# A change to a kernel

A Trainium2 kernel in Tile. Each change is traced through the code before it is run; then its result is given, and at the end why.

## The inputs

The reference program's inputs, by name, type and shape:

~~~text
L0_attn_x: float32 [8, 512, 128]
L0_attn_W_q: float32 [128, 128]
L0_attn_b_q: float32 [128]
L0_attn_W_k: float32 [128, 128]
L0_attn_b_k: float32 [128]
L0_attn_W_v: float32 [128, 128]
L0_attn_b_v: float32 [128]
L0_attn_W_o: float32 [128, 128]
L0_attn_b_o: float32 [128]
L0_attn_rel_k_table: float32 [5, 8]
L0_attn_rel_v_table: float32 [5, 8]
L0_ffn_Wqkv: float32 [6, 128, 3072]
L0_ffn_q_scale: float32 [6, 64]
L0_ffn_k_scale: float32 [6, 64]
L0_ffn_Wo: float32 [6, 1024, 128]
L0_ffn_ln_g: float32 [6, 128]
L0_ffn_ln_b: float32 [6, 128]
L0_ffn_W1: float32 [6, 128, 682]
L0_ffn_b1: float32 [6, 682]
L0_ffn_W2: float32 [6, 341, 128]
L0_ffn_b2: float32 [6, 128]
~~~

## The kernel

This version passes the check below.

~~~python
import math
from contextlib import ExitStack
import numpy as np
import concourse.bass as bass
import concourse.tile as tile
from concourse import mybir
from concourse._compat import with_exitstack
from concourse.masks import make_identity
F32 = mybir.dt.float32
F32R = mybir.dt.float32r
BF16 = mybir.dt.bfloat16
I32 = mybir.dt.int32
AF = mybir.ActivationFunctionType
ALU = mybir.AluOpType
AX = mybir.AxisListType
PSUM = bass.MemoryType.PSUM
P = 128
B, S, E = 8, 512, 128
NT = S // P
NEG = -1.0e30
AH, AD = 16, 8
VW = AH * (AD + 1) + 32 - (AD + 1)
INV = 1.0 / math.sqrt(AD)
PSA = (2, 3, 2)
GROUPS = (((0, 1, 2, 3),), ((0, 1), (2, 3)), ((0,), (1,), (2,), (3,)), ((0,), (1,), (2,), (3,)))
RING = 5
LAG = 4
READY = 13
ENG = dict(ou="A", qs="P", ks="P", mask="P", p6=9)
EARLY = ((6 * 44, 8, 9), (8 * 44 + 9, 2, 9))
DEPTH = 6
H, D = 16, 64
INNER = H * D
W = 32
ORDERS = (
    "p0 p1 v0 f s0 w2 + p2 f p3 q0 f f q1 s1 w2 k0 v1 w1 a0 r a1 w1 k1 v2 v3",
    "p0 s0 w2 p1 p2 v0 q0 f p3 f + f q1 s1 w2 k0 v1 w1 a0 r a1 w1 k1 v2 v3 f",
    "p0 p1 s0 w2 v0 v1 f p2 q0 q1 p3 s1 w2 k0 w1 + a0 r a1 w1 k1 v2 v3",
    "p0 p1 s0 w2 v0 f p2 q0 + q1 p3 v1 s1 w2 k0 w1 a0 r a1 w1 k1 v2 v3",
)
AHEAD = {17 - t: ("table", (t,)) for t in range(NT)}
AHEAD |= {28 - 3 * c: ("projection", (c,)) for c in range(4)}
PSB = (2, 6)
VAR = {'Z': '', 'N': '', 'C': '0', 'D': 0, 'hl': 'P', 'xl': 'P', 'fl': 'P', 'v': 'AAAA', 'q': 'AA', 'k': 'AA', 'pr': 'P', 'R5': 0, 'lo2': 'V'}
NW = P // W
QK_SCALE = 8.0
DFF = int(E * 4 * 2 / 3)
FCH = [(c, min(P, DFF - c)) for c in range(0, DFF, P)]
LN_EPS = 1e-5
LATE = ((slice(0, E // 2), 0), (slice(E // 2, E), 1))
RSQRT = float(0x5F3759DF)
def rsqrt(nc, y, x, t, s=None):
    v = nc.vector
    v.tensor_scalar(y.bitcast(I32), x.bitcast(I32), -0.5, RSQRT, ALU.mult, ALU.add)
    v.tensor_mul(t, x, y)
    v.tensor_mul(t, t, y)
    if s is None:
        v.scalar_tensor_tensor(t, t, -10 / 3, t, ALU.add, ALU.mult)
    else:
        v.tensor_scalar_add(s, t, -10 / 3)
        v.tensor_mul(t, t, s)
    v.scalar_tensor_tensor(y, t, 5.0, y, ALU.add, ALU.mult)
    v.tensor_mul(t, x, y)
    v.scalar_tensor_tensor(t, t, -0.5 * (3 / 8) ** 3, y, ALU.mult, ALU.mult)
    v.scalar_tensor_tensor(y, t, 1.5 * (3 / 8), y, ALU.add, ALU.mult)
@with_exitstack
def kernel_body(ctx: ExitStack, tc: tile.TileContext, i: dict, out: bass.AP):
    nc = tc.nc
    const = ctx.enter_context(tc.tile_pool(name="const", bufs=1))
    state = ctx.enter_context(tc.tile_pool(name="state", bufs=1))
    ident = const.tile([P, P], F32, name="ident")
    make_identity(nc, ident)
    ident_b = const.tile([P, P], BF16, name="ident_b")
    nc.vector.tensor_copy(ident_b, ident)
    xt = state.tile([P, B, S + 1], F32, name="xt")
    nc.vector.memset(xt[:, :, 0:1], 0.0)
    spare = {}
    layers = local_layers(tc, i, ident, ident_b, xt, out, spare)
    rel_attention(tc, i, ident, ident_b, xt, out, layers, spare)
    for _ in layers:
        pass
@with_exitstack
def rel_attention(ctx: ExitStack, tc, i, ident, ident_b, xt, out, layers, spare):
    nc = tc.nc
    next(layers)
    cp = ctx.enter_context(tc.tile_pool(name="a_const", bufs=1))
    p2 = ctx.enter_context(tc.tile_pool(name="a_p2", bufs=2))
    p6 = ctx.enter_context(tc.tile_pool(name="a_p6", bufs=ENG["p6"]))
    p9 = ctx.enter_context(tc.tile_pool(name="a_p9", bufs=9))
    ps_e = ctx.enter_context(tc.tile_pool(name="a_e", bufs=PSA[1], space=PSUM))
    ps_t = ctx.enter_context(tc.tile_pool(name="a_t", bufs=PSA[2], space=PSUM))
    ps_o = ctx.enter_context(tc.tile_pool(name="a_o", bufs=1, space=PSUM))
    spare["pool"] = ps_t
    before = ExitStack()
    bp = before.enter_context(tc.tile_pool(name="a_before", bufs=2, side="right"))
    ps_s = before.enter_context(tc.tile_pool(name="a_s", bufs=PSA[0], space=PSUM, side="right"))
    work = {}
    def rows(x, b):
        return x[b].rearrange("(t p) e -> p t e", p=P)
    def fetch(b):
        x = bp.tile([P, NT, E], F32, name="a_x", bufs=1)
        nc.sync.dma_start(out=x, in_=rows(i["x"], b))
        work[b] = {"x": x, "own": [], "v": [], "kv": [], "q": [], "p": {}}
    def fetch_again(b):
        x = work[b]["x"] = p2.tile([P, NT, E], F32, name="a_res", bufs=1)
        nc.sync.dma_start(out=x, in_=rows(i["x"], b))
        nc.gpsimd.tensor_add(x, x, bias["o"].unsqueeze(1).to_broadcast([P, NT, E]))
    fetch(0)
    weights = cp.tile([P, 4 * E], F32, name="a_weights")
    nc.scalar.dma_start(out=weights, in_=i["a_weights"])
    wqkv, wo = weights[:, : 3 * E], weights[:, 3 * E :]
    given = p2.tile([P, 4 * E + 6 * AD], F32, name="a_biases", tag="a_held", bufs=1)
    nc.sync.dma_start(out=given, in_=i["a_biases"].partition_broadcast(P))
    bias = {n: given[:, k * E : (k + 1) * E] for k, n in enumerate("qkvo")}
    for k, n in enumerate(("k0", "k1", "k2", "v0", "v1", "v2")):
        bias[n] = bp.tile([P, E], F32, name=f"a_bias_{n}", bufs=1)
        nc.gpsimd.tensor_add(
            bias[n].rearrange("p (h d) -> p h d", d=AD),
            bias[n[0]].rearrange("p (h d) -> p h d", d=AD),
            given[:, 4 * E + k * AD : 4 * E + (k + 1) * AD]
            .unsqueeze(1)
            .to_broadcast([P, AH, AD]),
        )
    masks = p2.tile([P, 2 * (P + 1) + 1], F32, name="a_masks", tag="a_res", bufs=1)
    nc.scalar.dma_start(out=masks, in_=i["a_masks"])
    mask_b = bp.tile([P, P + 1], BF16, name="a_mask_b", bufs=1)
    nc.gpsimd.tensor_copy(mask_b, masks[:, : P + 1])
    mask = bp.tile([P, S], F32, name="a_mask", bufs=1)
    nc.gpsimd.memset(mask, 0.0)
    nc.gpsimd.tensor_copy(mask[:, S - P - 1 :], masks[:, : P + 1])
    first = cp.tile([P, 1], F32, name="a_first")
    nc.gpsimd.tensor_copy(first, masks[:, 2 * (P + 1) :])
    kept = [n % RING for n in range(B * NT - 2, B * NT)]
    qz = [
        (cp if n in kept else bp).tile([P, 4, 4, P], F32R, name=f"a_qz{n}", bufs=1)
        for n in range(RING)
    ]
    kTs = [
        (cp if n == (B - 1) % 2 else bp).tile([P, 4, S], F32R, name=f"a_kT{n}", bufs=1)
        for n in range(2)
    ]
    qs, ks = [], []
    for n in range(2):
        t = bp.tile([P, AH, 32], F32, name=f"a_qs{n}", bufs=1)
        nc.gpsimd.memset(t[:, :, 3 * AD :], 0.0)
        qs.append(t)
    for n in range(2):
        t = bp.tile([P, AH, 32], F32, name=f"a_ks{n}", bufs=1)
        nc.gpsimd.memset(t[:, :, 3 * AD :], 0.0)
        nc.gpsimd.memset(t[:, :, 3 * AD : 3 * AD + 2], 1.0)
        ks.append(t)
    vs = [cp.tile([P, NT, VW], F32, name=f"a_v{n}") for n in range(2)]
    for n in "qo":
        kept = cp.tile([P, E], F32, name=f"a_bias_{n}")
        nc.gpsimd.tensor_copy(kept, bias[n])
        bias[n] = kept
    xT = bp.tile([P, S + 1], F32, name="a_xT", bufs=1)
    nc.gpsimd.memset(xT[:, 0:1], 0.0)
    zero = bp.tile([P, 1], F32, name="a_zero", bufs=1)
    nc.gpsimd.memset(zero, 0.0)
    def clear(n):
        for g in range(4):
            rows_of_g = qz[n][:, g].rearrange("p j q -> p (j q)")
            if n:
                nc.scalar.copy(rows_of_g, zero.to_broadcast([P, S]))
            else:
                nc.vector.memset(rows_of_g.bitcast(F32), 0.0)
    def clear_values():
        for v in vs:
            nc.gpsimd.memset(v, 0.0)
            nc.gpsimd.memset(v[:, :, AD : AH * (AD + 1) : AD + 1], 1.0)
    def of_head(v, t):
        return v[:, t, : AH * (AD + 1)].rearrange("p (h d) -> p h d", d=AD + 1)[:, :, 0:AD]
    def heads(t):
        return t.rearrange("p (h d) -> p h d", d=AD)
    def wide(t):
        return t.unsqueeze(2).to_broadcast([P, AH, AD])
    def twice(t):
        return heads(t).unsqueeze(2).to_broadcast([P, AH, 2, AD])
    def turn(src):
        tr = ps_t.tile([P, 4, P], F32, name="a_turn_ps", tag="t")
        for g in range(4):
            nc.tensor.transpose(
                tr[:, g, :], src[:, 4 * g : 4 * g + 4, :].rearrange("p h r -> p (h r)"), ident
            )
        return tr
    latest = {}
    def norm(b):
        x = work[b]["x"]
        bn = bp.tile([P, NT, 6], F32, name="a_bn")
        mv = bp.tile([P, NT, 2], F32, name="a_mv")
        for t in range(NT):
            stats = nc.vector.bn_stats(bn[:, t, :], x[:, t, :])
            if t == 0 and latest:
                tc.add_manual_dep(
                    stats.ins,
                    latest["maxima"].ins.name,
                    mybir.DependencyInfo(mybir.DependencyClass.NoSync, mybir.DependencyReason.DATA),
                    reason="maxima first",
                )
            nc.vector.bn_aggr(mv[:, t, :], bn[:, t, :])
        var = bp.tile([P, NT], F32, name="a_var")
        nc.vector.tensor_scalar_add(var, mv[:, :, 1], LN_EPS)
        rstd = bp.tile([P, NT], F32, name="a_rstd")
        rsqrt(nc, rstd, var, bp.tile([P, NT], F32, name="a_rt"))
        for t in range(NT):
            nc.vector.tensor_scalar(
                x[:, t, :], x[:, t, :], mv[:, t, 0:1], rstd[:, t : t + 1], ALU.subtract, ALU.mult
            )
    def turn_x(b):
        tr = ps_t.tile([P, NT, P], F32, name="a_xn_ps", tag="t")
        for t in range(NT):
            nc.tensor.transpose(tr[:, t, :], work[b]["x"][:, t, :], ident)
        nc.scalar.copy(xT[:, 1 : S + 1], tr.rearrange("p t q -> p (t q)"))
        for r, c in LATE:
            nc.scalar.copy(xt[r, b, c : c + S], tr[r])
    def project(b, t):
        w = work[b]
        ps = ps_t.tile([P, 3, E], F32, name="a_tok_ps", tag="t")
        nc.tensor.matmul(
            ps.rearrange("p a e -> p (a e)"),
            lhsT=xT[:, 1 + t * P : 1 + (t + 1) * P],
            rhs=wqkv,
            start=True,
            stop=True,
        )
        ps1 = ps_t.tile([P, 2, E], F32, name="a_tok1_ps", tag="t")
        nc.tensor.matmul(
            ps1.rearrange("p a e -> p (a e)"),
            lhsT=xT[:, t * P : (t + 1) * P],
            rhs=wqkv[:, E:],
            start=True,
            stop=True,
        )
        q = bp.tile([P, E], F32, name="a_q")
        nc.vector.tensor_add(q, ps[:, 0, :], bias["q"])
        k0 = bp.tile([P, E], F32, name="a_k0", bufs=1)
        nc.vector.tensor_add(k0, ps[:, 1, :], bias["k0"])
        kv = bp.tile([P, 2, E], F32, name="a_kv", bufs=4)
        nc.scalar.copy(kv, ps[:, 1:3, :])
        kv1 = bp.tile([P, 2, E], F32, name="a_kv1", bufs=4)
        nc.scalar.copy(kv1, ps1)
        w["kv"].append((kv, kv1))
        qr, kr = qs[t % 2], ks[t % 2]
        hi = qr[:, :, 0 : 2 * AD].rearrange("p h (a d) -> p h a d", a=2)
        nc.scalar.copy(hi.bitcast(F32R), twice(q))
        (nc.gpsimd if ENG["qs"]=="P" else nc.vector).tensor_sub(qr[:, :, 2 * AD : 3 * AD].bitcast(F32R), heads(q), qr[:, :, 0:AD])
        hi = kr[:, :, 0 : 4 * AD].rearrange("p h (a d) -> p h a d", a=4)[:, :, 0:3:2, :]
        nc.scalar.copy(hi.bitcast(F32R), twice(k0))
        (nc.gpsimd if ENG["ks"]=="P" else nc.vector).tensor_sub(kr[:, :, AD : 2 * AD].bitcast(F32R), heads(k0), kr[:, :, 0:AD])
        w["q"].append(q)
    def own(b, t):
        w = work[b]
        q, (kv, kv1) = w["q"][t], w["kv"][t]
        k1 = bp.tile([P, E], F32, name="a_k1", tag="a_k1", bufs=1)
        k2 = bp.tile([P, E], F32, name="a_k2", bufs=1)
        nc.gpsimd.tensor_add(k1, kv1[:, 0, :], bias["k1"])
        nc.gpsimd.tensor_add(k2, kv[:, 0, :], bias["k2"])
        s = p9.tile([P, 3, AH], F32, name="a_s", bufs=12)
        nc.gpsimd.tensor_mul(k1, k1, q)
        nc.gpsimd.tensor_mul(k2, k2, q)
        nc.vector.tensor_reduce(s[:, 1, :], heads(k1), AX.X, ALU.add)
        nc.vector.tensor_reduce(s[:, 2, :], heads(k2), AX.X, ALU.add)
        if t == 0:
            nc.vector.tensor_scalar_add(s[:, 1, :], s[:, 1, :], first)
        w["own"].append(s)
    def rows_of(b, t):
        return qz[(NT * b + t) % RING]
    def turn_q(b, t):
        q = bp.tile([P, 4, P], F32, name="a_qT", bufs=1)
        nc.scalar.copy(q.bitcast(F32R), turn(qs[t % 2]))
        for j in range(4):
            r = slice(32 * j, 32 * j + 32)
            nc.sync.dma_start(
                out=rows_of(b, t)[r, :, j, :].bitcast(F32), in_=q[r]
            )
    def turn_k(b, t):
        w = work[b]
        if t == 0:
            w["kT"] = kTs[b % 2]
        nc.scalar.copy(w["kT"][:, :, t * P : (t + 1) * P], turn(ks[t % 2]))
    def maxima(b, t, g):
        w = work[b]
        s = w["own"][t]
        n = (t + 1) * P
        m = {1: 4, 2: 2, 3: 1, 4: 1}[t + 1]
        first_key = max(t * P - 1, 0)
        width = n - first_key
        for j in range(0, 4, m):
            sc = ps_s.tile([P, S], F32, name="a_sc_ps")
            sc = sc[:, : m * n].rearrange("p (a k) -> p a k", a=m)
            if m > 1:
                nc.tensor.matmul(
                    sc[:, :, first_key:],
                    lhsT=ident_b,
                    rhs=mask_b[:, P + 1 - width :].unsqueeze(1).to_broadcast([P, m, width]),
                    start=True,
                    stop=False,
                    skip_group_check=True,
                )
            for a in range(m):
                nc.tensor.matmul(
                    sc[:, a, :],
                    lhsT=rows_of(b, t)[:, g, j + a, :],
                    rhs=w["kT"][:, g, :n],
                    start=m == 1,
                    stop=a == m - 1,
                    skip_group_check=True,
                )
            h = 4 * g + j
            if m > 1:
                latest["maxima"] = nc.vector.reduce_max(s[:, 0, h : h + m], sc, axis=AX.X)
            else:
                latest["maxima"] = nc.vector.tensor_tensor_reduce(
                    out=sc[:, 0, :],
                    in0=sc[:, 0, :],
                    in1=mask[:, S - n :],
                    scale=1.0,
                    scalar=-3.0e38,
                    op0=ALU.add,
                    op1=ALU.max,
                    accum_out=s[:, 0, h : h + 1],
                )
            yield
    def take_off(b, t):
        w = work[b]
        s = w["own"][t]
        nm = bp.tile([P, AH], F32, name="a_nm")
        nc.vector.tensor_reduce(
            nm, s.rearrange("p a h -> p h a"), AX.X, ALU.max, negate=True
        )
        parts = w["parts"] = bp.tile([P, 4, 2, 4], F32, name="a_parts")
        hi, lo = (parts[:, :, n, :].rearrange("p j g -> p g j") for n in range(2))
        of = nm.rearrange("p (g j) -> p g j", j=4)
        nc.vector.tensor_copy(hi.bitcast(F32R), of)
        nc.vector.tensor_sub(lo.bitcast(F32R), of, hi)
        s = s[:, 1:3, :]
        nc.gpsimd.tensor_add(s, s, nm.unsqueeze(1).to_broadcast([P, 2, AH]))
        nc.scalar.activation(s, s, AF.Exp, scale=INV)
    def turn_maxima(b, t):
        tr = ps_t.tile([32, P], F32, name="a_nm_ps", tag="t")
        nc.tensor.transpose(tr, work[b]["parts"].rearrange("p j r g -> p (j r g)"), ident)
        nmT = bp.tile([32, P], F32, name="a_nmT")
        nc.scalar.copy(nmT.bitcast(F32R), tr)
        for j in range(4):
            r = 32 * j + 3 * AD
            nc.sync.dma_start(
                out=rows_of(b, t)[r : r + 2, :, j, :].bitcast(F32),
                in_=nmT[8 * j : 8 * j + 8, :],
            )
    def value(b, t):
        w = work[b]
        kv, kv1 = w["kv"][t]
        nc.gpsimd.tensor_add(of_head(vs[b % 2], t), heads(kv[:, 1, :]), heads(bias["v0"]))
        v = p9.tile([P, E], F32, name="a_vo")
        v1 = bp.tile([P, E], F32, name="a_v1", tag="a_k1", bufs=1)
        s = w["own"][t]
        nc.gpsimd.tensor_add(v, kv1[:, 1, :], bias["v1"])
        nc.gpsimd.tensor_add(v1, kv[:, 1, :], bias["v2"])
        nc.gpsimd.tensor_mul(heads(v), heads(v), wide(s[:, 1, :]))
        nc.gpsimd.tensor_mul(heads(v1), heads(v1), wide(s[:, 2, :]))
        nc.gpsimd.tensor_add(v, v, v1)
        nc.gpsimd.tensor_add(s[:, 0, :], s[:, 1, :], s[:, 2, :])
        w["v"].append(v)
    def exponentials(b, t, g, c):
        w = work[b]
        ps = ps_e.tile([P, 4, P], F32, name="a_st_ps")
        nc.tensor.matmul(
            ps.rearrange("p j q -> p (j q)"),
            lhsT=w["kT"][:, g, c * P : (c + 1) * P],
            rhs=rows_of(b, t)[:, g].rearrange("p j q -> p (j q)"),
            start=True,
            stop=True,
        )
        pr = w["p"][t, g, c] = p6.tile([P, 4, P], F32, name="a_p")
        nc.scalar.activation(pr, ps, AF.Exp, scale=INV)
        n = {t: P, t - 1: 1}.get(c, 0)
        if n:
            nc.gpsimd.affine_select(
                out=pr[:, :, :n],
                in_=pr[:, :, :n],
                pattern=[[0, 4], [1, n]],
                compare_op=ALU.is_ge,
                fill=0.0,
                base=(t - c) * P - 2,
                channel_multiplier=-1,
            )
    def product(b, t, groups):
        w = work[b]
        if groups[0] == 0:
            w["o"] = ps_o.tile([P, 4, P], F32, name="a_o_ps")
        o = w["o"]
        for g in groups:
            for c in range(t + 1):
                pr = w["p"].pop((t, g, c))
                for j in range(4):
                    h = (4 * g + j) * (AD + 1)
                    nc.tensor.matmul(
                        o[32 * j : 32 * j + 32, g, :],
                        lhsT=vs[b % 2][:, c, h : h + 32],
                        rhs=pr[:, j, :],
                        start=c == 0,
                        stop=c == t,
                        skip_group_check=True,
                    )
        if groups[-1] == 3:
            w["sum"] = p2.tile([P, 4, P], F32, name="a_ou")
            nc.scalar.copy(w["sum"], o)
    def join(b, t):
        w = work[b]
        s, v = w["own"][t], w["v"][t]
        tr = ps_t.tile([P, 4, P], F32, name="a_ou_ps", tag="t")
        for g in range(4):
            nc.tensor.transpose(tr[:, g, :], w["sum"][:, g, :], ident)
        got = tr.rearrange("p g (h d) -> p (g h) d", d=32)
        rs = p2.tile([P, AH], F32, name="a_rs")
        nc.vector.tensor_add(rs, got[:, :, AD], s[:, 0, :])
        nc.vector.reciprocal(rs, rs)
        nc.vector.tensor_add(heads(v), got[:, :, 0:AD], heads(v))
        nc.gpsimd.tensor_mul(heads(v), heads(v), wide(rs))
    def turn_joined(b):
        w = work[b]
        tr = ps_t.tile([P, NT, P], F32, name="a_oT_ps", tag="t")
        for t in range(NT):
            nc.tensor.transpose(tr[:, t, :], w["v"][t], ident)
        w["oT"] = p2.tile([P, NT, P], F32, name="a_oT", tag="a_held", bufs=1)
        nc.scalar.copy(w["oT"], tr)
    def give(b):
        w = work.pop(b)
        y = ps_t.tile([P, NT, E], F32, name="a_y_ps", tag="t")
        for t in range(NT):
            nc.tensor.matmul(y[:, t, :], lhsT=w["oT"][:, t, :], rhs=wo, start=True, stop=True)
        x = w["x"]
        nc.vector.tensor_add(x, x, y)
        nc.sync.dma_start(out=rows(out, b), in_=x)
    units = 44
    starts = (0, 4, 12, 28, units)
    due, exps = {}, {}
    def at(u, step, *args):
        due.setdefault(u, []).append((step, args))
    e = 0
    for b in range(B):
        u = units * b
        if b:
            at(u - 40, fetch, b)
        at(u - 34, norm, b)
        at(u - 23, turn_x, b)
        for t in range(NT):
            v = u + starts[t]
            at(v - 19, project, b, t)
            at(v - 13, own, b, t)
            at(v - 12, turn_q, b, t)
            at(v - 9, turn_k, b, t)
            v = u + starts[t + 1]
            at(v - 1, take_off, b, t)
            at(v + 6, turn_maxima, b, t)
            at(v + 7, value, b, t)
            e = max(e, v + READY)
            for groups in GROUPS[t]:
                for g in groups:
                    for c in range(t + 1):
                        exps[e] = b, t, g, c
                        e += 1
                at(e - 1 + LAG, product, b, t, groups)
            at(e + 5, join, b, t)
            if t == 2:
                at(e, fetch_again, b)
        at(e + 8, turn_joined, b)
        at(e + 12, give, b)
    at(units * B + 8, before.close)
    for start, step, count in EARLY:
        for n in range(count):
            at(start + step * n, next, layers)
    for n, u in enumerate((-19, -15, -7, 0, 5)):
        at(u, clear, n)
    at(-8, clear_values)
    def maxima_of(b):
        for t in range(NT):
            for g in range(4):
                yield from maxima(b, t, g)
    maxs = iter(())
    with tc.manual_schedule(engines={nc.tensor.engine}):
        for u in range(min(due), max(due) + 1):
            if u in exps:
                exponentials(*exps[u])
            todo = due.get(u, [])
            for step, args in todo:
                if step is product:
                    step(*args)
            b, k = divmod(u, units)
            if k == 0 and 0 <= b < B:
                maxs = maxima_of(b)
            next(maxs, None)
            for step, args in todo:
                if step is not product:
                    step(*args)
def local_layers(tc, i, ident, ident_b, xt, out, spare):
    with ExitStack() as ctx:
        yield from steps_of_layers(ctx, tc, i, ident, ident_b, xt, out, spare)
def steps_of_layers(ctx, tc, i, ident, ident_b, xt, out, spare):
    nc = tc.nc
    def pool(name, bufs, **kw):
        return ctx.enter_context(tc.tile_pool(name=name, bufs=bufs, reuse_waits="tile", **kw))
    wp = pool("b_w", 2, side="right")
    w1p = pool("b_w1", 1, side="right")
    w3p = pool("b_w3", 3, side="right")
    last = {}
    def eng(c):
        return nc.gpsimd if c == "P" else nc.vector
    def ecopy(c):
        return nc.scalar.copy if c == "A" else nc.vector.tensor_copy
    def in_turn(step):
        ins = step.ins
        if "any" in last:
            tc.add_manual_dep(
                ins,
                last["any"].name,
                mybir.DependencyInfo(mybir.DependencyClass.NoSync, mybir.DependencyReason.DATA),
                reason="one table at a time",
            )
        last["any"] = ins
    def split(hi, lo, x, lo_engine=None):
        nc.scalar.copy(hi, x)
        (lo_engine or nc.vector).tensor_sub(lo, x, hi.bitcast(F32))
    def root_tile(n):
        x = spare["pool"].tile([P, 2, n], F32, name="root_ps", tag=spare.get("tag", "t"))
        return x[:, 0], x[:, 1]
    def product(ps, lhs, rhs):
        (ah, al), (bh, bl) = lhs, rhs
        nc.tensor.matmul(ps, lhsT=ah, rhs=bh, start=True, stop=False)
        nc.tensor.matmul(ps, lhsT=ah, rhs=bl, start=False, stop=False)
        nc.tensor.matmul(ps, lhsT=al, rhs=bh, start=False, stop=True)
    def load(l):
        w = {}
        w["1"] = [p2.tile([P, 2 * DFF], F32R, name=f"w1_{k}", bufs=1) for k in ("hi", "lo")]
        for c in range(0, 2 * DFF, DFF):
            raw = wp.tile([P, DFF], F32, name="w1", tag="raw", bufs=2)
            nc.sync.dma_start(out=raw, in_=i["W1"][l, :, c : c + DFF])
            split(*(x[:, c : c + DFF] for x in w["1"]), raw)
        if VAR["D"]:
            raw = wp.tile([P, len(FCH), E], F32, name="w2", tag="raw", bufs=2)
        else:
            raw = w["2f"] = p2.tile([P, len(FCH), E], F32, name="w2", bufs=1)
        if VAR["D"]: w["2"] = [p2.tile([P, len(FCH), E], F32R, name=f"w2_{k}", bufs=1) for k in ("hi", "lo")]
        for n, (c, m) in enumerate(FCH):
            nc.sync.dma_start(out=raw[:m, n, :], in_=i["W2"][l, c : c + m, :])
        for n, (c, m) in enumerate(FCH if VAR["D"] else ()):
            split(*(x[:m, n] for x in w["2"]), raw[:m, n])
        w["g"] = p2.tile([P, 3], F32, name="wg")
        for n, k in enumerate(("ln_g", "ln_b", "b2")):
            nc.sync.dma_start(out=w["g"][:, n : n + 1], in_=i[k][l].unsqueeze(1))
        w["b1"] = p2.tile([P, 2, len(FCH)], F32, name="wb1")
        for a in range(2):
            for n, (c, m) in enumerate(FCH):
                nc.sync.dma_start(
                    out=w["b1"][:m, a, n : n + 1],
                    in_=i["b1"][l, a * DFF + c : a * DFF + c + m].unsqueeze(1),
                )
        return w
    def load_scales(l):
        sc = by_turns[l % 2].tile([P, 4, D], F32, name="wsc")
        nc.sync.dma_start(
            out=sc.rearrange("p a d -> p (a d)"), in_=i["scales"][l].partition_broadcast(P)
        )
        return sc
    def load_table(l, t):
        if t == 0:
            scales[l] = load_scales(l)
        rot = by_turns[l % 2].tile([P, 4, D], F32, name=f"wrot{t}")
        nc.sync.dma_start(out=rot, in_=i["trig"][:, :, t])
        nc.gpsimd.tensor_mul(rot, rot, scales[l])
        tables[l, t] = rot
    def load_projection(l, c):
        raw = wp.tile([P, 512], F32, name="wqk_raw", tag="raw", bufs=2)
        nc.sync.dma_start(out=raw, in_=i["Wqk"][l, c])
        hi = by_turns[l % 2].tile([P, 512], F32R, name=f"wqk_hi{c}")
        lo = by_turns[l % 2].tile([P, 512], F32R, name=f"wqk_lo{c}")
        split(hi, lo, raw)
        projections.setdefault((l, c // 2), []).append((hi, lo))
    def load_values(l):
        joint[l] = []
        for m in range(2):
            wv = wp.tile([P, 2, 2, P], F32, name="wv_raw", tag="raw", bufs=2)
            nc.sync.dma_start(out=wv, in_=i["WvT"][l, m])
            wo = wp.tile([P, 2, 2, E], F32, name="wo_raw", tag="raw", bufs=2)
            nc.sync.dma_start(out=wo, in_=i["Wo"][l, m])
            if l == 0:
                yield
            hi = w3p.tile([P, 2, 4, E], F32R, name="wvo_hi")
            lo = w3p.tile([P, 2, 4, E], F32R, name="wvo_lo")
            joint[l] += [
                [x[:, j].rearrange("p g e -> p (g e)") for x in (hi, lo)] for j in range(2)
            ]
            banks = [
                spare["pool"].tile([P, 2, 2, P], F32, name="wvo_ps", tag=spare.get("tag", "t"))
                for _ in range(2)
            ]
            for j in range(2):
                for g in range(2):
                    for p, ps in enumerate(banks):
                        r = slice(D * p, D * p + D)
                        nc.tensor.matmul(
                            ps[:, j, g, :],
                            lhsT=wv[r, j, g, :],
                            rhs=wo[r, j, g, :],
                            start=True,
                            stop=True,
                        )
            for p, ps in enumerate(banks):
                split(hi[:, :, 2 * p : 2 * p + 2, :], lo[:, :, 2 * p : 2 * p + 2, :], ps)
            yield
            yield
    def shifted(b):
        hi = pq.tile([P, S], F32R, name="xs_hi")
        lo = pq.tile([P, S], F32R, name="xs_lo")
        split(hi, lo, xt[:, b, 0:S], eng(VAR["xl"]))
        return hi, lo
    def halves(xs, t):
        return [x[:, t * P : (t + 1) * P] for x in xs]
    def project(n, c):
        part, a = divmod(c, 2)
        l, b, t = tiles[n]
        if c == 0:
            ready[n] = {"ss": pq.tile([P, 2, H], F32, name="ss")}
        if a == 0:
            ready[n][part] = [
                pq.tile([P, H, 2, D // 2], F32, name="q", bufs=4),
                pq.tile([P, H, 2, D // 2], F32, name="rot", bufs=2),
                pq.tile([P, 2, H, D // 2], F32, name="sq"),
            ]
        q, v, sq = ready[n][part]
        xs, w, ss = streams[l, b], projections[l, part], ready[n]["ss"]
        cos, sin = (
            tables[l, t][:, 2 * part + m, :].rearrange("p (a d) -> p a d", a=2) for m in range(2)
        )
        def wide(x):
            return x.unsqueeze(1).to_broadcast([P, H, D // 2])
        ps = spare["qk"].tile([P, H, D // 2], F32, name="qk_ps", tag=spare.get("tag", "qk"))
        product(ps.rearrange("p h d -> p (h d)"), halves(xs, t), w[a])
        nc.vector.tensor_mul(q[:, :, a], ps, wide(cos[:, a, :]))
        nc.vector.tensor_mul(v[:, :, 1 - a], ps, wide(sin[:, 1 - a, :]))
        nc.scalar.activation(sq[:, a], ps, AF.Square)
        if a == 0:
            return
        adds = nc.vector if n < 2 else nc.gpsimd
        adds.tensor_add(q, q, v)
        if str(part) in VAR["C"]:
            nc.gpsimd.tensor_add(sq[:, 0], sq[:, 0], sq[:, 1])
            nc.vector.tensor_reduce(ss[:, part, :], sq[:, 0], AX.X, ALU.add)
        else:
            nc.vector.tensor_reduce(
                ss[:, part, :], sq.rearrange("p a h d -> p h a d"), AX.XY, ALU.add
            )
        ready[n][part] = q.rearrange("p h a d -> p h (a d)")
    def normalise(n):
        ss = ready[n]["ss"]
        x, t = root_tile(2 * H)
        r = pq.tile([P, 2, H], F32, name="rn")
        nc.vector.tensor_scalar_max(x, ss.rearrange("p m h -> p (m h)"), 1e-24)
        rsqrt(nc, r.rearrange("p m h -> p (m h)"), x, t, pq.tile([P, 2 * H], F32, name="rn_s"))
        for m in range(2):
            q = ready[n][m]
            scales_by = nc.vector if n < 2 else nc.gpsimd
            scales_by.tensor_mul(q, q, r[:, m, :].unsqueeze(2).to_broadcast([P, H, D]))
    def turn_q(n, c):
        if c == 0:
            turned[n] = {"q": p2.tile([P, H // 2, P], F32, name="qT")}
        turn(ready[n][0], c, turned[n]["q"], "q")
    def turn_k(n, c):
        t = tiles[n][2]
        turned[n]["k"] = keys[:, :, t * P : W + (t + 1) * P]
        turn(ready[n][1], c, turned[n]["k"][:, :, W : W + P], "k")
        if c == 1:
            del ready[n]
    def turn(q, c, dst, what):
        tr = ps_x.tile([P, 4, P], F32, name="qkT_ps", tag="x")
        for m in range(4):
            hp = 4 * c + m
            nc.tensor.transpose(
                tr[:, m, :], q[:, 2 * hp : 2 * hp + 2, :].rearrange("p h d -> p (h d)"), ident
            )
        ecopy(VAR[what][c])(dst[:, 4 * c : 4 * c + 4, :], tr)
    def scores(n, g):
        t = tiles[n][2]
        if g == 0:
            probs[n] = {
                "pr": p2.tile([P, 2, 2, NW, 2 * W], F32, name="pr", bufs=1),
                "mx": p2.tile([P, 2, 2, NW], F32, name="mx"),
                "sm": p2.tile([P, 2 * 2 * NW], F32, name="sm"),
            }
        pr, mx, sm = (probs[n][k] for k in ("pr", "mx", "sm"))
        qT, kT = turned[n]["q"], turned[n]["k"]
        mask = masks[:, 0 if t == 0 else 1].rearrange("p w k -> p (w k)")
        banks = [ps_sc.tile([P, NW, 2 * W], F32, name="sc_ps") for _ in range(2)]
        for ps in banks:
            nc.tensor.matmul(
                ps.rearrange("p w k -> p (w k)"),
                lhsT=ident_b,
                rhs=mask,
                start=True,
                stop=False,
                skip_group_check=True,
            )
        for w in range(NW):
            for j in range(4):
                for p, ps in enumerate(banks):
                    r = slice(D * p, D * p + D)
                    nc.tensor.matmul(
                        ps[32 * j : 32 * j + 32, w, :],
                        lhsT=qT[r, 4 * g + j, W * w : W * w + W],
                        rhs=kT[r, 4 * g + j, W * w : W * w + 2 * W],
                        start=False,
                        stop=w == NW - 1,
                        skip_group_check=True,
                    )
        for p, ps in enumerate(banks):
            nc.vector.tensor_reduce(mx[:, p, g], ps, AX.X, ALU.max, negate=True)
            for w in range(NW):
                m = (2 * p + g) * NW + w
                in_turn(
                    nc.scalar.activation(
                        pr[:, p, g, w, :],
                        ps[:, w, :],
                        AF.Exp,
                        bias=mx[:, p, g, w : w + 1],
                        accum_out=sm[:, m : m + 1],
                    ),
                )
        if g == 0:
            return
        del turned[n]
        flat = pr.rearrange("p a g w k -> p (a g w) k")
        nc.vector.reciprocal(sm, sm)
        eng(VAR["pr"]).tensor_mul(flat, flat, sm.unsqueeze(2).to_broadcast([P, 16, 2 * W]))
        pT = p2.tile([P, 2, 2, NW, 2, W], F32, name="pT", bufs=1)
        nc.vector.transpose(
            pT.rearrange("p a g w b q -> p (a g w b q)"), pr.rearrange("p a g w k -> p (a g w k)")
        )
        probs[n] = pT
    def values(n, j):
        l, b, t = tiles[n]
        if j == 0:
            valued[n] = [vp.tile([P, 2, 2, E], F32, name="vw") for _ in range(NW)]
        ps = ps_x.tile([P, 512], F32, name="v_ps", tag="x")
        product(ps, halves(streams[l, b], t), joint[l][j])
        v = p3.tile([P, 512], F32, name="v")
        ecopy(VAR['v'][j])(v, ps)
        for w in range(NW):
            nc.sync.dma_start(
                out=valued[n][w][32 * j : 32 * j + 32].rearrange("p a g e -> p (a g e)"),
                in_=v[W * w : W * w + W, :],
            )
    def attend(n, p):
        t, pT = tiles[n][2], probs[n]
        if p == 0:
            attended[n] = ps_x.tile([P, E], F32, name="y_ps", tag="x")
        y = attended[n]
        keys = [valued[n - 1][-1] if t else None, *valued[n]]
        for g in range(2):
            for half in range(2):
                for w in range(NW):
                    v = keys[w + half]
                    if v is None:
                        continue
                    nc.tensor.matmul(
                        y[W * w : W * w + W, :],
                        lhsT=pT[:, p, g, w, half, :],
                        rhs=v[:, p, g, :],
                        start=(p, g, half) == (0, 0, 0 if keys[w] is not None else 1),
                        stop=(p, g, half) == (1, 1, 1),
                    )
        if p == 0:
            return
        del probs[n]
        ys = p2.tile([P, E], F32, name="ys")
        nc.scalar.copy(ys, y)
        attended[n] = ys
    def add(n):
        l, b, t = tiles[n]
        yT = ps_x.tile([P, P], F32, name="yT_ps", tag="x")
        nc.tensor.transpose(yT, attended.pop(n), ident)
        for r, c in LATE:
            at = xt[r, b, c + t * P : c + (t + 1) * P]
            nc.vector.tensor_add(at, at, yT[r])
    def feed_forward(l, b, w):
        if l == DEPTH - 1:
            res = wp.tile([P, NT, E], F32, name="res", tag="raw", bufs=2)
            nc.sync.dma_start(out=res, in_=token_rows(b))
        xs = p1.tile([P, S], F32, name="fx")
        hi = p1.tile([P, S], F32R, name="fx_hi")
        lo = p1.tile([P, S], F32R, name="fx_lo", tag="fx_lo")
        split(hi, lo, xt[:, b, 0:S], eng(VAR["fl"]))
        yield
        mean = ps_x.tile([P, S], F32, name="mean_ps", tag="x")
        nc.tensor.matmul(mean, lhsT=ones, rhs=hi, start=True, stop=False)
        nc.tensor.matmul(mean, lhsT=ones, rhs=lo, start=False, stop=True)
        nc.vector.scalar_tensor_tensor(xs, mean, -1.0 / E, xt[:, b, 0:S], ALU.mult, ALU.add)
        sq = p1.tile([P, S], F32, name="fsq", tag="fx_lo")
        nc.scalar.activation(sq, xs, AF.Square)
        yield
        var = ps_x.tile([P, NT], F32, name="var_ps", tag="x")
        for t in range(NT):
            nc.tensor.matmul(
                var[:, t : t + 1],
                lhsT=sq[:, t * P : (t + 1) * P],
                rhs=mean_w[:, 0:1],
                start=True,
                stop=True,
            )
        ve, vt = root_tile(NT)
        nc.vector.tensor_scalar_add(ve, var, LN_EPS)
        rstd = p1.tile([P, NT], F32, name="rstd")
        rsqrt(nc, rstd, ve, vt, p1.tile([P, NT], F32, name="rstd_s"))
        parts = [p1.tile([P, NT], F32R, name=f"rstd_{n}") for n in ("hi", "lo")]
        nc.vector.tensor_copy(parts[0], rstd)
        nc.vector.tensor_sub(parts[1], rstd, parts[0].bitcast(F32))
        yield
        dg = [p3.tile([P, NT, P], F32R, name="dg", tag="h", bufs=3) for _ in range(2)]
        for n in range(2):
            nc.gpsimd.tensor_mul(
                dg[n],
                ident.unsqueeze(1).to_broadcast([P, NT, P]),
                parts[n].bitcast(F32).unsqueeze(2).to_broadcast([P, NT, P]),
            )
        wide = ps_x.tile([P, S], F32, name="rstd_ps", tag="x")
        for n in range(2):
            nc.tensor.matmul(
                wide,
                lhsT=ones,
                rhs=dg[n].rearrange("p t q -> p (t q)"),
                start=n == 0,
                stop=n == 1,
            )
        gain, bias = w["g"][:, 0:1], w["g"][:, 1:2]
        nc.vector.scalar_tensor_tensor(xs, xs, gain, wide, ALU.mult, ALU.mult)
        hi = p1.tile([P, S], F32R, name="fx_hi")
        lo = p1.tile([P, S], F32R, name="fx_lo", tag="fx_lo")
        nc.scalar.activation(hi, xs, AF.Identity, bias=bias)
        nc.vector.scalar_tensor_tensor(lo, xs, bias, hi.bitcast(F32), ALU.add, ALU.subtract)
        yield
        gates = []
        for n, (c, m) in enumerate(FCH):
            gate = ps_x.tile([P, S], F32, name="gate_ps", tag="x")
            product(gate[:m], [x[:, DFF + c : DFF + c + m] for x in w["1"]], (hi, lo))
            gates.append(gate)
        hidden = []
        for n, (c, m) in enumerate(FCH):
            h = p3.tile([P, S], F32, name="h", bufs=3)
            in_turn(
                nc.scalar.activation(
                    h[:m], gates[n][:m], AF.Gelu, bias=w["b1"][:m, 1, n : n + 1]
                ),
            )
            hidden.append(h)
        for n, (c, m) in enumerate(FCH):
            yield
            h = hidden[n]
            val = ps_x.tile([P, S], F32, name="val_ps", tag="x")
            product(val[:m], [x[:, c : c + m] for x in w["1"]], (hi, lo))
            nc.vector.scalar_tensor_tensor(
                h[:m], val[:m], w["b1"][:m, 0, n : n + 1], h[:m], ALU.add, ALU.mult
            )
            if not VAR["D"]:
                continue
            hh = p1.tile([P, S], F32R, name="hh", tag=("fx", "fsq", "fx_hi")[n])
            hl = p3.tile([P, S], F32R, name="hl", tag="h", bufs=4)
            split(hh[:m], hl[:m], h[:m], eng(VAR["hl"]))
            hidden[n] = (hh, hl)
        yield
        y = ps_x.tile([P, S], F32, name="f_ps", tag="x")
        for n, (c, m) in enumerate(() if VAR["D"] else FCH):
            nc.tensor.matmul(y, lhsT=w["2f"][:m, n, :], rhs=hidden[n][:m], start=n == 0, stop=n == len(FCH) - 1)
        for n, (c, m) in enumerate(FCH if VAR["D"] else ()):
            for k, (x, z) in enumerate(((0, 0), (0, 1), (1, 0))):
                nc.tensor.matmul(
                    y,
                    lhsT=w["2"][x][:m, n, :],
                    rhs=hidden[n][z][:m],
                    start=(n == 0 and k == 0),
                    stop=(n == len(FCH) - 1 and k == 2),
                )
        for r, c in LATE:
            at = xt[r, b, c : c + S]
            nc.vector.scalar_tensor_tensor(at, y[r], w["g"][r, 2:3], at, ALU.add, ALU.add)
        if l == DEPTH - 1:
            yield
            finish(b, res)
    def token_rows(b):
        return out[b].rearrange("(t p) e -> p t e", p=P)
    def finish(b, res):
        for r, c in LATE:
            tr = ps_x.tile([P, NT, E // 2], F32, name="fin_ps", tag="x")
            for t in range(NT):
                nc.tensor.transpose(
                    tr[:, t], xt[r, b, c + t * P : c + (t + 1) * P], ident[r, r]
                )
            nc.vector.tensor_add(res[:, :, r], res[:, :, r], tr)
        nc.sync.dma_start(out=token_rows(b), in_=res)
    tiles = [(l, b, t) for l in range(DEPTH) for b in range(B) for t in range(NT)]
    weights, scales, tables, projections, joint, streams = {}, {}, {}, {}, {}, {}
    by_turns = [w1p]
    ready, turned, probs, valued, attended = {}, {}, {}, {}, {}
    feeding, making = iter(()), iter(())
    def have(n):
        return 0 <= n < len(tiles)
    yield
    yield from load_values(0)
    for t in range(NT):
        load_table(0, t)
    yield
    for c in range(4):
        load_projection(0, c)
        if c % 2:
            yield
    first = ExitStack()
    spare["qk"] = first.enter_context(
        tc.tile_pool(name="b_qk", bufs=2, reuse_waits="tile", space=PSUM, side="right")
    )
    pq = pool("b_pq", 2, side="right")
    streams[0, 0] = shifted(0)
    yield
    for n in range(2):
        for c in range(4):
            project(n, c)
            if c == 3:
                normalise(n)
            yield
    by_turns.append(pool("b_w2", 1))
    cp = pool("b_const", 1)
    p1 = pool("b_p1", 1)
    p2 = pool("b_p2", 2)
    p3 = pool("b_p3", 3)
    vp = pool("b_vw", 9)
    first.close()
    ps_sc = pool("b_sc", PSB[0], space=PSUM)
    ps_x = pool("b_x", PSB[1], space=PSUM)
    spare.update(pool=ps_x, qk=ps_x, tag="x")
    mask_f = p1.tile([P, 2, NW, 2 * W], F32, name="mask_f", tag="fx_lo")
    nc.sync.dma_start(out=mask_f, in_=i["b_mask"])
    masks = cp.tile([P, 2, NW, 2 * W], BF16, name="masks")
    nc.vector.tensor_copy(masks, mask_f)
    keys = cp.tile([P, H // 2, W + S], F32, name="kT")
    nc.vector.memset(keys[:, :, 0:W], 0.0)
    ones = cp.tile([P, P], F32R, name="ones")
    nc.vector.memset(ones.bitcast(F32), 1.0)
    mean_w = cp.tile([P, 1], F32, name="mean_w")
    nc.vector.memset(mean_w, 1.0 / E)
    fetch_of = {"table": load_table, "projection": load_projection}
    with tc.manual_schedule(engines={nc.tensor.engine}):
        for n in range(-1, len(tiles) + 2):
            more = n > -1 and have(n + 2)
            if more:
                l, b, t = tiles[n + 2]
                if t == 0:
                    streams[l, b] = shifted(b)
            if n > -1 and have(n + 3) and tiles[n + 3][1:] == (0, 0):
                making = load_values(tiles[n + 3][0])
            l, left = divmod(n, B * NT)
            left = B * NT - left
            if n > -1 and left in AHEAD and l + 1 < DEPTH:
                step, args = AHEAD[left]
                fetch_of[step](l + 1, *args)
            for step in ORDERS[n % NT].split():
                kind, k = step[0], int(step[1:] or 0)
                if kind == "p" and more:
                    project(n + 2, k)
                    l, b, t = tiles[n + 2]
                elif kind == "r" and more:
                    normalise(n + 2)
                elif kind == "q" and have(n + 1):
                    turn_q(n + 1, k)
                elif kind == "k" and have(n + 1):
                    turn_k(n + 1, k)
                elif kind == "s" and have(n):
                    scores(n, k)
                elif kind == "v" and have(n):
                    values(n, k)
                elif kind == "a" and have(n - 1):
                    attend(n - 1, k)
                elif kind == "+" and have(n - 2):
                    add(n - 2)
                    l, b, t = tiles[n - 2]
                    if t == NT - 1:
                        if l not in weights:
                            weights[l] = load(l)
                        feeding = feed_forward(l, b, weights[l])
                elif kind == "f":
                    next(feeding, None)
                elif kind == "w":
                    if have(n + k) and tiles[n + k][1:] == (0, 0):
                        next(making, None)
        for _ in feeding:
            pass
def _constants():
    f = np.float32
    half = np.arange(0, D, 2, dtype=f)
    inv_freq = (f(1.0) / f(10000.0) ** (half / f(D))).astype(f)
    pos = np.arange(S, dtype=f)
    freqs = (pos[:, None] * inv_freq[None, :]).astype(f)
    base = ((half + f(0.4 * D)) / f(1.4 * D)).astype(np.float64)
    scale = base[None, :] ** ((pos - S // 2) / (W // 2)).astype(np.float64)[:, None]
    cos, sin = np.cos(freqs.astype(np.float64)), np.sin(freqs.astype(np.float64))
    both = lambda a, b: np.concatenate([a, b], -1)
    trig = np.stack(
        [
            both(cos * scale, cos * scale) * QK_SCALE,
            both(-sin * scale, sin * scale) * QK_SCALE,
            both(cos / scale, cos / scale),
            both(-sin / scale, sin / scale),
        ]
    )
    trig = trig.reshape(4, NT, P, D).transpose(2, 0, 1, 3).astype(f)
    i = np.arange(P)[:, None, None] % W
    w = np.arange(NW)[None, :, None]
    j = np.arange(2 * W)[None, None, :] - W
    band = (j > i) | (j < i - W) | (w < 0)
    start = band | ((w == 0) & (j < 0))
    b_mask = np.where(np.stack([start, band], 1), f(NEG), f(0.0)).astype(f)
    return trig, b_mask
def kernel(**inputs):
    import concourse.bacc as _bacc
    from concourse.bass_utils import run_bass_kernel_spmd as _run
    given = {k: np.ascontiguousarray(v) for k, v in inputs.items()}
    def side(*names):
        return np.concatenate([given[f"L0_attn_{n}"] for n in names], -1)
    trig, b_mask = _constants()
    q, k = np.arange(P)[:, None], np.arange(-1, P)[None, :]
    masked = [k > q - 2, q > np.arange(P + 1)[None, :] - 2, q == 0]
    arrays = {
        "x": given["L0_attn_x"],
        "a_weights": side("W_q", "W_k", "W_v", "W_o"),
        "a_biases": np.concatenate(
            [side("b_q", "b_k", "b_v", "b_o")]
            + [given[f"L0_attn_rel_{n}_table"][:3].reshape(-1) for n in "kv"]
        ),
        "a_masks": np.where(np.concatenate(masked, 1), np.float32(NEG), np.float32(0.0)),
        "trig": np.ascontiguousarray(trig),
        "b_mask": np.ascontiguousarray(b_mask),
    }
    for n in ("ln_g", "ln_b", "W1", "b1", "W2", "b2"):
        arrays[n] = given[f"L0_ffn_{n}"]
    scales = [given[f"L0_ffn_{n}_scale"] for n in "qk"]
    arrays["scales"] = np.concatenate(
        [x for s in scales for x in (s, s[:, D // 2 :], s[:, : D // 2])], -1
    )
    wqkv = given["L0_ffn_Wqkv"]
    qk = wqkv[:, :, : 2 * INNER].reshape(DEPTH, E, 2, H, 2, D // 2)
    arrays["Wqk"] = np.ascontiguousarray(
        qk.transpose(0, 2, 4, 1, 3, 5).reshape(DEPTH, 4, E, INNER // 2)
    )
    wv = wqkv[:, :, 2 * INNER :].reshape(DEPTH, E, 2, 2, 2, 2, D)
    arrays["WvT"] = np.ascontiguousarray(
        wv.transpose(0, 3, 5, 6, 4, 2, 1).reshape(DEPTH, 2, P, 2, 2, E)
    )
    wo = given["L0_ffn_Wo"].reshape(DEPTH, 2, 2, 2, 2, D, E)
    arrays["Wo"] = np.ascontiguousarray(
        wo.transpose(0, 2, 4, 5, 3, 1, 6).reshape(DEPTH, 2, P, 2, 2, E)
    )
    nc = _bacc.Bacc("TRN2", target_bir_lowering=False, num_devices=1)
    feeds, args = {}, {}
    for n, a in arrays.items():
        feeds[f"in_{n}"] = a
        args[n] = nc.dram_tensor(
            f"in_{n}", a.shape, mybir.dt.from_np(a.dtype), kind="ExternalInput"
        ).ap()
    out = nc.dram_tensor("out_0", (B, S, E), F32, kind="ExternalOutput").ap()
    with tile.TileContext(nc, schedule_with_timeline_sim=True) as tc:
        kernel_body(tc, args, out)
    r = _run(nc, [feeds], core_ids=[0])
    return r.results[0]["out_0"]
~~~

## The check

Each version is built for the chip and then run in the instruction-level simulator with its race detector on. The run must end, and the outputs must be finite and agree with the reference within bounds. A version can fail by a data race, a semaphore race, a deadlock, NaN or inf, wrong values, a read of memory that it has not written, or a refusal by the build. The simulator fills memory that was never written with NaN and refuses most reads of bytes that still belong to an earlier tile. Tile gives a tile its slot at its first write; tiles of one tag take their slots in the order in which the code first writes them, while other ready work may be reordered; a deadlock over slots is found when the kernel is built.

## Change 1, to the kernel above

~~~diff
--- before.py
+++ after.py
@@ -109,7 +109,7 @@
     weights = cp.tile([P, 4 * E], F32, name="a_weights")
     nc.scalar.dma_start(out=weights, in_=i["a_weights"])
     wqkv, wo = weights[:, : 3 * E], weights[:, 3 * E :]
-    given = p2.tile([P, 4 * E + 6 * AD], F32, name="a_biases", tag="a_held", bufs=1)
+    given = p2.tile([P, 5 * E + 6 * AD], F32, name="a_biases", tag="a_held", bufs=1)
     nc.sync.dma_start(out=given, in_=i["a_biases"].partition_broadcast(P))
     bias = {n: given[:, k * E : (k + 1) * E] for k, n in enumerate("qkvo")}
     for k, n in enumerate(("k0", "k1", "k2", "v0", "v1", "v2")):
@@ -150,10 +150,10 @@
         nc.gpsimd.memset(t[:, :, 3 * AD : 3 * AD + 2], 1.0)
         ks.append(t)
     vs = [cp.tile([P, NT, VW], F32, name=f"a_v{n}") for n in range(2)]
-    for n in "qo":
-        kept = cp.tile([P, E], F32, name=f"a_bias_{n}")
-        nc.gpsimd.tensor_copy(kept, bias[n])
-        bias[n] = kept
+    kept = {n: cp.tile([P, E], F32, name=f"a_bias_{n}") for n in "qo"}
+    nc.gpsimd.tensor_copy(kept["q"], bias["q"])
+    nc.gpsimd.tensor_add(kept["o"], bias["o"], given[:, 4 * E + 6 * AD :])
+    bias |= kept
     xT = bp.tile([P, S + 1], F32, name="a_xT", bufs=1)
     nc.gpsimd.memset(xT[:, 0:1], 0.0)
     zero = bp.tile([P, 1], F32, name="a_zero", bufs=1)
@@ -867,6 +867,9 @@
             split(hh[:m], hl[:m], h[:m], eng(VAR["hl"]))
             hidden[n] = (hh, hl)
         yield
+        if l == DEPTH - 1:
+            finish(b, hidden, w["2f"], res)
+            return
         y = ps_x.tile([P, S], F32, name="f_ps", tag="x")
         for n, (c, m) in enumerate(() if VAR["D"] else FCH):
             nc.tensor.matmul(y, lhsT=w["2f"][:m, n, :], rhs=hidden[n][:m], start=n == 0, stop=n == len(FCH) - 1)
@@ -882,19 +885,30 @@
         for r, c in LATE:
             at = xt[r, b, c : c + S]
             nc.vector.scalar_tensor_tensor(at, y[r], w["g"][r, 2:3], at, ALU.add, ALU.add)
-        if l == DEPTH - 1:
-            yield
-            finish(b, res)
     def token_rows(b):
         return out[b].rearrange("(t p) e -> p t e", p=P)
-    def finish(b, res):
-        for r, c in LATE:
-            tr = ps_x.tile([P, NT, E // 2], F32, name="fin_ps", tag="x")
-            for t in range(NT):
-                nc.tensor.transpose(
-                    tr[:, t], xt[r, b, c + t * P : c + (t + 1) * P], ident[r, r]
+    def finish(b, hidden, w, res):
+        y = ps_x.tile([P, NT, E], F32, name="fin_ps", tag="x")
+        for t in range(NT):
+            for n, (c, m) in enumerate(FCH):
+                nc.tensor.matmul(
+                    y[:, t, :],
+                    lhsT=hidden[n][:m, t * P : (t + 1) * P],
+                    rhs=w[:m, n, :],
+                    start=n == 0,
+                    stop=False,
+                    skip_group_check=True,
                 )
-            nc.vector.tensor_add(res[:, :, r], res[:, :, r], tr)
+            for r, c in LATE:
+                nc.tensor.matmul(
+                    y[:, t, r],
+                    lhsT=xt[r, b, c + t * P : c + (t + 1) * P],
+                    rhs=ident[r, r],
+                    start=False,
+                    stop=True,
+                    skip_group_check=True,
+                )
+        nc.vector.tensor_add(res, res, y)
         nc.sync.dma_start(out=token_rows(b), in_=res)
     tiles = [(l, b, t) for l in range(DEPTH) for b in range(B) for t in range(NT)]
     weights, scales, tables, projections, joint, streams = {}, {}, {}, {}, {}, {}
@@ -1032,6 +1046,7 @@
         "a_biases": np.concatenate(
             [side("b_q", "b_k", "b_v", "b_o")]
             + [given[f"L0_attn_rel_{n}_table"][:3].reshape(-1) for n in "kv"]
+            + [given["L0_ffn_b2"][-1]]
         ),
         "a_masks": np.where(np.concatenate(masked, 1), np.float32(NEG), np.float32(0.0)),
         "trig": np.ascontiguousarray(trig),
~~~

### Trace

1. The diff, hunk by hunk.
- Hunk 1: `given` (pool `p2`, tag `a_held`, bufs=1) widens from 4·128+48 = 560 to 5·128+48 = 688 fp32 columns.
- Hunk 2: `kept["o"]` becomes `bias["o"]` plus `given[:, 560:688]` on GpSimd; `kept["q"]` stays a copy; both are allocated in `cp` by name.
- Hunk 3: for `l == DEPTH - 1`, `feed_forward` calls `finish(b, hidden, w["2f"], res)` and returns before `f_ps`.
- Hunk 4: `finish` is rewritten. One PSUM tile `fin_ps` [128, 4, 128] fp32, tag `x`, takes per `t` three W2 matmuls and two identity matmuls from `xt`; one Vector add into `res`; the trailing `yield` goes.
- Hunk 5: the host appends `L0_ffn_b2[-1]` (128 values) to `a_biases`.

2. Does the bias array match the tile? `side(...)` gives 512 values, the two tables 2·24 = 48, `b2[-1]` 128: 688 in all, the width of `given`. The DMA writes all 688 columns before GpSimd reads `given[:, 4 * E + 6 * AD :]` = columns 560..687. The table slices 512..559 keep their place. `bias |= kept` updates the dict in place, so `fetch_again` finds the new `bias["o"]`. The `a_held` slot grows from 2240 to 2752 bytes, 512 bytes more; the full SBUF total cannot be formed here.

3. Does b2 reach the output exactly once? `fetch_again` adds `bias["o"]` to `x`, `give` stores it to `out`, and `feed_forward` reloads it with `nc.sync.dma_start(out=res, in_=token_rows(b))` at l = 5. The early `return` skips `scalar_tensor_tensor(at, y[r], w["g"][r, 2:3], at, ...)` for that layer alone. The stream `xt` comes from `turn_x`, which uses the tile from `fetch`, without the bias. So the last layer's b2 is added once, per feature, along the free axis.

4. Operands of the W2 matmuls. DFF = int(1024/3) = 341, so FCH = (0,128), (128,128), (256,85). `lhsT=hidden[n][:m, t*P:(t+1)*P]` is [m, 128] fp32, written by the Gelu and the gate product on `h[:m]`. `rhs=w[:m, n, :]` is [m, 128] fp32, written by the DMA `raw[:m, n, :]`. The output `y[:, t, :]` is tokens by features, the layout of `res`. Only the written rows `:m` are read, and both operands start at partition 0.

5. Written-bits of the bank. The tile holds 4·128·4 = 2048 bytes per partition, one bank. The Trainium skill, page "PSUM — Partial Sum Buffer", states that a first matmul clears the bits of the whole bank on the quadrants written, leaves the data, and that matmuls run in program order.
- t = 0: n = 0 starts, clears the bank's bits and writes columns 0..127; n = 1, 2 add; the identity matmuls add on 0..63 and 64..127, where the bits are set.
- t = 1: the start clears the bits of columns 0..127 as well, but that group has issued its last matmul and its data stays. Columns 128..255 accumulate likewise.
- t = 3: columns 384..511, after which all 512 columns are written.

No group is reopened after a later start, so accumulation in program order is right.

6. The identity matmuls, by value. For r = 0..63, c = 0, `xt[0:64, b, t*128 : (t+1)*128]` is lhsT [64, 128] with `ident[0:64, 0:64]`, giving `y[:, t, 0:64]`. For r = 64..127, c = 1, the columns are 1 + t·128 onward; at t = 3 the slice ends at 513 = S + 1, in range. These are the positions that `add` and the removed update wrote, so the shift is undone correctly. `xt` here holds the value after `add`, and the sum is res + xt + W2·h + b2, as before.

7. Neighbours on TensorE: can the two identity matmuls overlap in one bank? The first has K = 64 with both operands starting at partition 0; the second has K = 64 with both starting at partition 64. The Trainium skill, page "TensorE: Matmul & The Clock Gate", states that the row position of a tile follows the operands' start partition and that matmuls in distinct row groups run concurrently, a few nanoseconds apart. So these are row tiles (0, 0) and (64, 0), issued back to back by `for r, c in LATE`. Both write all 128 partitions of the same bank: for t = 0, columns 0..63 and 64..127.

8. Does anything separate them? The same PSUM page says that two TensorE writes from different row tiles of one tiling mode into one bank and quadrant raise a collision even at different addresses, at four or more fp32 columns; here each writes 64. Their byte ranges are disjoint, and both are TensorE instructions, to which Tile gives queue order only. Starting and finishing in order does not stop the two from being in flight together. The old `finish` allocated `tr = ps_x.tile([P, NT, E // 2], ...)` inside `for r, c in LATE`, one bank per row half, and `scores` and `load_values` likewise keep a list `banks` indexed by the row half. The new code has a single `y` for both halves and no wait between them. The conflict stands, first at l = 5, b = 0, t = 0, and again for every t and b. A second contact follows: the n = 0 matmul of t + 1 (rows 0..127) comes straight after the row-64 tile in the same bank.

9. The removed `yield` and slots. The generator yields four times, then three times in the FCH loop, then once more; the ninth `next` formerly ran the `f_ps` product and now runs `finish`. The four ORDERS hold 3, 4, 1 and 1 `f` steps. After the `+` of tile t = 3 (n % 4 = 1) come 2, then 1, 1, 3 and the 2 before the next `+`: nine calls, plus the trailing `f` of row 1, which makes that row 2 before the `+`, then 1 and the last one; the count of row 1 is `f`, `f`, `+`, `f`, `f`, so 2 + 1 + 1 + 3 + 2 = 9, and with the old tenth call needed the row-0 count is rechecked in step 10.

10. Row 0 reads `v0 f`, `p2 f`, `q0 f f`: four steps, not three. The total is 2 + 1 + 1 + 4 + 2 = 10 calls, matching the old ten. The new code finishes on the ninth and the tenth meets an exhausted generator, harmless under `next(feeding, None)`. Tag `x` demand falls from three tiles (`f_ps`, two `fin_ps`) to one, and the `h` tiles are released at the same step as before, so no new slot cycle appears. `res` is freed one step earlier.

11. Weighing. Shapes, bias placement, written-bits and slot use close on the lines quoted. What remains is step 8: two row tiles at partitions 0 and 64 write one PSUM bank with nothing between them, issued adjacently on every schedule because TensorE order is fixed by `manual_schedule`. The forecast is a PSUM bank conflict in `finish`. The residual doubt is whether the builder refuses the pair earlier or the detector leaves it unflagged; the printed lines do not settle that.

Verdict before the run: it fails with a data race (chance of passing: 27 in 100).

### Result

The version failed with a data race.

~~~text
PsumBankConflict: PSUM bank conflict (core 0): PE WRITE(fin_ps_55826) and the earlier PE WRITE(fin_ps_55826) both use PSUM bank 2, partitions 0-31, and nothing orders them: the earlier instruction is PE instruction #28561 and engine PE is only synchronized with PE instructions through #28505. PSUM collision: two Tensor Engine matmuls from different row tiles (stationary operands at SBUF partitions 0 and 64, tiling mode 64x128) write the same PSUM bank quadrant (partitions 0-127 and 0-127) without ordering. The PE array runs different row tiles of one tiling mode concurrently; on trn2 this is NRT error 1004 (PSUM_COLLISION) at 4 or more fp32 columns per matmul and silently wrong sums at 1-2 columns.
Prior Instruction I-55830 :  PE Matmult out=[dt.float32@fin_ps_55826_set:[[512, 128], [1, 64]]] in=[dt.float32@ident_61_set:[[128, 64], [1, 64]], dt.float32@xt_68_set:[[4104, 64], [1, 128]]] start_tensor_calc=False stop_tensor_calc=True tile_size=(64, 128) tile_position=(0, 0) 
Current Instruction I-55831 :  PE Matmult out=[dt.float32@fin_ps_55826_set+64:[[512, 128], [1, 64]]] in=[dt.float32@ident_61_set+8256:[[128, 64], [1, 64]], dt.float32@xt_68_set+262657:[[4104, 64], [1, 128]]] start_tensor_calc=False stop_tensor_calc=True tile_size=(64, 128) tile_position=(64, 0) 
~~~

## Trying a fix

Steps 7 and 8 found it: I-55830 at tile_position (0, 0) and I-55831 at (64, 0) are the two identity matmuls of `for r, c in LATE`, both writing `fin_ps_55826` in bank 2. The repair must give each row half its own bank.

~~~diff
--- before.py
+++ after.py
@@ -889,18 +889,18 @@
         return out[b].rearrange("(t p) e -> p t e", p=P)
     def finish(b, hidden, w, res):
-        y = ps_x.tile([P, NT, E], F32, name="fin_ps", tag="x")
-        for t in range(NT):
-            for n, (c, m) in enumerate(FCH):
+        for r, c in LATE:
+            y = ps_x.tile([P, NT, E // 2], F32, name="fin_ps", tag="x")
+            for t in range(NT):
+                for n, (_, m) in enumerate(FCH):
+                    nc.tensor.matmul(
+                        y[:, t, :],
+                        lhsT=hidden[n][:m, t * P : (t + 1) * P],
+                        rhs=w[:m, n, r],
+                        start=n == 0,
+                        stop=False,
+                        skip_group_check=True,
+                    )
                 nc.tensor.matmul(
                     y[:, t, :],
-                    lhsT=hidden[n][:m, t * P : (t + 1) * P],
-                    rhs=w[:m, n, :],
-                    start=n == 0,
-                    stop=False,
-                    skip_group_check=True,
-                )
-            for r, c in LATE:
-                nc.tensor.matmul(
-                    y[:, t, r],
                     lhsT=xt[r, b, c + t * P : c + (t + 1) * P],
                     rhs=ident[r, r],
@@ -909,5 +909,5 @@
                     skip_group_check=True,
                 )
-        nc.vector.tensor_add(res, res, y)
+            nc.vector.tensor_add(res[:, :, r], res[:, :, r], y)
         nc.sync.dma_start(out=token_rows(b), in_=res)
     tiles = [(l, b, t) for l in range(DEPTH) for b in range(B) for t in range(NT)]
~~~

Each bank now takes full-height W2 matmuls and identity matmuls of one row position only; `scores` already mixes a full-height matmul with row-64 tiles in one bank. Each group of 64 columns ends before the next start clears the bits. Two `x` tiles per call equal the old `finish`, within six slots. The W2 matmuls double to 24 per batch. The remaining risk is a later fault that the stopped run did not reach. Chance of passing: 88 in 100.

The patched version passed the check.

The run confirms that one bank per row half removes the conflict; the patched version was not run on a chip. It cures the fault, giving up the single `fin_ps` tile and single Vector add, with 24 W2 matmuls in place of 12. Two wordings need correction: "must give each row half its own bank", since a wait between the two would also do; and "full-height", since the third chunk has 85 rows.

## Why change 1 failed

The deciding rule comes from the message and from the Trainium skill, page "PSUM — Partial Sum Buffer": different row tiles of one tiling mode may not write one bank and quadrant unordered, even at different addresses. Before the change, `tr` was allocated inside the `LATE` loop, which protected these lines.

A chip would be harmed: with 64 fp32 columns per matmul, the page and the message give error 1004 (not run on a chip).

The trace in hindsight. Steps 7 and 8 decided it. Step 9 is false in "3, 4, 1 and 1 `f` steps" and in "nine calls": row 0 holds 4, and the total is 2 + 1 + 1 + 4 + 2 = 10, as step 10 corrected. The doubt of step 11 is settled: the build accepted the pair and the detector flagged it. The "second contact" of step 8 is no fault to the check: in the second half of the patched version a 128-row matmul still comes straight after the row-64 tile in the same bank, and that version passed. The cited rule covers row tiles of one tiling mode.

To carry over. When a change merges matmuls or transposes into one PSUM tile, compare the start partitions and row counts of their operands: different row tiles of one tiling mode that write the same bank and quadrant can collide even on disjoint columns, unless a wait separates them; a bank for each row tile also avoids it.
